# A change to a kernel

A Trainium2 kernel in Tile for eight cores. Each change is traced through the code before it is run; then its result is given, and at the end why.

## The inputs

From the reference program:

~~~python
kernel_name = 'mk_sandwich_d1_jaxref_r8_deb0f5'
~~~

The reference program's inputs, by name, type and shape, before any split over the cores:

~~~text
L0_attn_x: bfloat16 [8, 1024, 128]
L0_attn_Wq: bfloat16 [128, 128]
L0_attn_bq: bfloat16 [128]
L0_attn_Wk: bfloat16 [128, 128]
L0_attn_bk: bfloat16 [128]
L0_attn_Wv: bfloat16 [128, 128]
L0_ffn_w1_w: bfloat16 [512, 128]
L0_ffn_w1_s: bfloat16 [512]
L0_ffn_w2_w: bfloat16 [512, 128]
L0_ffn_w2_s: bfloat16 [512]
L0_ffn_h1_w: bfloat16 [512, 512]
L0_ffn_h1_s: bfloat16 [512]
L0_ffn_h2_w: bfloat16 [512, 512]
L0_ffn_h2_s: bfloat16 [512]
L0_ffn_w3_w: bfloat16 [128, 512]
L0_ffn_w3_s: bfloat16 [128]
~~~

## The kernel

This version passes the check below.

~~~python
import numpy as np
import ml_dtypes
from concourse import mybir
BF = mybir.dt.bfloat16
F32 = mybir.dt.float32
AF = mybir.ActivationFunctionType
OP = mybir.AluOpType
ET = mybir.EngineType
GAMMA = 0.96875
EPS = 1e-5
def input_shard_spec():
    return {"L0_attn_x": (("core_a", "core_b", "hbm"), None, None)}
def kernel(tc, ins, outs):
    nc = tc.nc
    PE, ACT, DVE, POOL = nc.tensor, nc.scalar, nc.vector, nc.gpsimd
    out = outs[0]
    x_d = ins["L0_attn_x"][0]
    p = np.arange(128)
    pos = 2 * p[:, None] + np.arange(2)[None, :]
    colpos = pos.T.reshape(256)
    g = np.float64(GAMMA)
    causal = (colpos[None, None, :] >= pos[:, :, None]).reshape(128, 512)
    idc_np = np.concatenate([np.eye(128), np.eye(128) - 1.0 / 128.0], axis=1)
    idc_d = nc.inline_tensor(idc_np.astype(ml_dtypes.bfloat16), name="idc")
    msk_d = nc.inline_tensor(causal.astype(ml_dtypes.bfloat16), name="msk")
    cst_d = nc.inline_tensor(np.concatenate([g ** pos, EPS * g ** (-2.0 * pos)], axis=1).astype(np.float32), name="cst")
    with (
        tc.sbuf_pool(name="const", bufs=1) as cp,
        tc.sbuf_pool(name="work", bufs=4) as wp,
        tc.psum_pool(name="pmm", bufs=5) as pmm,
        tc.psum_pool(name="pac", bufs=1) as pac,
        tc.manual_schedule(engines={ET.PE, ET.Activation, ET.DVE, ET.Pool}),
    ):
        def mm():
            return pmm.tile([128, 512], F32, name="mm")
        every = [cp.tile([128, 8, 2, 128], BF, name=f"every{q}") for q in range(4)]
        x_sb = cp.tile([128, 8, 128], BF, name="x_sb")
        xv = x_d.rearrange("(q p t) h -> p q t h", q=4, p=128)
        xs = x_sb[:].rearrange("p (q t) h -> p q t h", t=2)
        wn = cp.tile([128, 3, 128], BF, name="wn")
        xT = [cp.tile([128, 1, 512], BF, name=f"xT{h}") for h in range(2)]
        idc = cp.tile([128, 2, 128], BF, name="idc")
        msk = cp.tile([128, 512], BF, name="msk")
        cst = cp.tile([128, 4], F32, name="cst")
        brep = cp.tile([128, 2, 128], BF, name="brep")
        srow = cp.tile([17, 128], BF, name="srow")
        w12T = cp.tile([128, 2, 512], BF, name="w12T")
        hT = [cp.tile([128, 4, 512], BF, name=f"hT{i}") for i in range(2)]
        w3n = cp.tile([128, 512], BF, name="w3n")
        sy = nc.sync
        sy.dma_start(out=wn[:, 0, :], in_=ins["L0_attn_Wq"][:, :])
        POOL.dma_start(out=idc[:], in_=idc_d[:, :].rearrange("p (a b) -> p a b", a=2))
        sy.dma_start(out=xs[:, 0:2], in_=xv[:, 0:2])
        sy.dma_start(out=wn[:, 1, :], in_=ins["L0_attn_Wk"][:, :])
        sy.dma_start_transpose(out=xT[0][:], in_=x_d[0:512, :])
        POOL.dma_start(out=wn[:, 2, :], in_=ins["L0_attn_Wv"][:, :])
        POOL.dma_start(out=brep[:, 1, :], in_=ins["L0_attn_bk"].rearrange("(o h) -> o h", o=1).broadcast_to([128, 128]))
        POOL.dma_start(out=brep[:, 0, :], in_=ins["L0_attn_bq"].rearrange("(o h) -> o h", o=1).broadcast_to([128, 128]))
        sy.dma_start(out=msk[:], in_=msk_d[:, :])
        POOL.dma_start(out=cst[:], in_=cst_d[:, :])
        sy.dma_start(out=xs[:, 2:4], in_=xv[:, 2:4])
        sy.dma_start_transpose(out=xT[1][:], in_=x_d[512:1024, :])
        sy.dma_start_transpose(out=w12T[:, 0:1, :], in_=ins["L0_ffn_w1_w"][:, :])
        sy.dma_start_transpose(out=w12T[:, 1:2, :], in_=ins["L0_ffn_w2_w"][:, :])
        for i, n in enumerate(("w1_s", "w2_s", "h1_s", "h2_s")):
            POOL.dma_start(out=srow[4 * i:4 * i + 4, :], in_=ins["L0_ffn_" + n].rearrange("(m p) -> m p", m=4))
        POOL.dma_start(out=srow[16:17, :], in_=ins["L0_ffn_w3_s"].rearrange("(m p) -> m p", m=1))
        sy.dma_start_transpose(out=hT[0][:], in_=ins["L0_ffn_h1_w"][:, :])
        sy.dma_start(out=w3n[:], in_=ins["L0_ffn_w3_w"][:, :])
        sy.dma_start_transpose(out=hT[1][:], in_=ins["L0_ffn_h2_w"][:, :])
        ID, CE = idc[:, 0, :], idc[:, 1, :]
        GPOS, EPSG = cst[:, 0:2], cst[:, 2:4]
        mh = cp.tile([128, 4], F32, name="mh")
        epst = cp.tile([128, 1], F32, name="epst")
        jk = cp.tile([128, 4], F32, name="jk")
        DVE.memset(epst[:], EPS)
        DVE.memset(mh[:], -0.5)
        ACT.activation(jk[:, 0:1], epst[:], AF.Sqrt)
        def rstd_act(dst, var, bias):
            sd = wp.tile([128, 2], F32, name="rs_sd")
            ACT.activation(sd[:], var, AF.Sqrt, bias=bias)
            DVE.reciprocal(dst, sd[:])
            return sd
        def rstd_pool(dst, var, eps_add=None):
            n = var.shape[1]
            if eps_add is not None:
                tmp = wp.tile([128, 2], F32, name="rs_tmp")
                POOL.tensor_scalar(tmp[:, :n], var, eps_add[0], eps_add[1], OP.mult, OP.add)
                var = tmp[:, :n]
            POOL.tensor_tensor(dst, var, mh[:, :n], OP.pow)
        wT = cp.tile([128, 3, 128], BF, name="wT")
        w1 = cp.tile([128, 3, 128], BF, name="w1")
        ps_w = [None, None]
        def prep_stage1():
            ps_w[0] = mm()
            for i in range(2):
                PE.matmul(ps_w[0][:, 128 * i:128 * i + 128], lhsT=wn[:, i, :], rhs=ID, start=True, stop=True)
            ACT.activation(w1[:, 0:2].rearrange("p a b -> p (a b)"), ps_w[0][:, :256], AF.Copy)
        def prep_stage2():
            ps_w[1] = mm()
            PE.matmul(ps_w[1][:, 0:256], lhsT=CE, rhs=w1[:, 0:2].rearrange("p a b -> p (a b)"), start=True, stop=True)
            ACT.activation(wT[:, 0:2].rearrange("p a b -> p (a b)"), ps_w[1][:, :256], AF.Copy)
        def prep_v1():
            PE.matmul(ps_w[0][:, 256:384], lhsT=wn[:, 2, :], rhs=CE, start=True, stop=True)
            ACT.activation(w1[:, 2, :], ps_w[0][:, 256:384], AF.Copy)
        def prep_v2():
            PE.matmul(ps_w[1][:, 256:384], lhsT=CE, rhs=w1[:, 2, :], start=True, stop=True)
            ACT.activation(wT[:, 2, :], ps_w[1][:, 256:384], AF.Copy)
        x1 = cp.tile([128, 8, 128], F32, name="x1")
        x1nT = [cp.tile([128, 512], BF, name=f"x1nT{h}") for h in range(2)]
        Sps = pac.tile([128, 128], F32, name="Sps")
        pa = pac.tile([128, 4, 128], F32, name="pa")
        tps = pac.tile([128, 4, 256], BF, name="tps")
        Q = [dict() for _ in range(4)]
        def T(q, key, shape, dt=F32):
            Q[q][key] = t = cp.tile(shape, dt, name=f"{key}_{q}")
            return t
        def stats(q, key, src):
            st = wp.tile([128, 2, 6], F32, name=key + "_st")
            ag = T(q, key, [128, 2, 2])
            for t in range(2):
                DVE.bn_stats(st[:, t, :], src[:, 2 * q + t, :])
            for t in range(2):
                DVE.bn_aggr(ag[:, t, :], st[:, t, :])
        def ln1_sd(q):
            sd = T(q, "sd", [128, 2])
            ACT.activation(sd[:], Q[q]["l1"][:, :, 1], AF.Sqrt, bias=epst[:])
        def ln1_diag(q, split):
            dg = T(q, "dg", [128, 2, 128], BF)
            sd = Q[q]["sd"]
            DVE.tensor_scalar(dg[:, 0, :], ID, sd[:, 0:1], None, OP.mult)
            if split:
                ACT.activation(dg[:, 1, :], ID, AF.Copy, scale=sd[:, 1:2])
            else:
                DVE.tensor_scalar(dg[:, 1, :], ID, sd[:, 1:2], None, OP.mult)
        def ln1_small(q):
            var = Q[q]["l1"][:, :, 1]
            vs = T(q, "vs", [128, 2])
            ep = T(q, "ep", [128, 2])
            DVE.scalar_tensor_tensor(vs[:], var, EPS, GPOS, OP.add, OP.mult)
            DVE.reciprocal(vs[:], vs[:])
            DVE.scalar_tensor_tensor(ep[:], var, EPS, EPSG, OP.add, OP.mult)
        def xcols(q, t=None):
            v = xT[q // 2][:, 0, 256 * (q % 2):256 * (q % 2) + 256].rearrange("h (p t) -> h t p", t=2)
            return v if t is None else v[:, t, :]
        def qk_mm(q):
            ps, dg = mm(), Q[q]["dg"]
            Q[q]["pqk"] = ps
            for i, w in enumerate((1, 0)):
                o = ps[:, 256 * i:256 * i + 256]
                PE.matmul(o.rearrange("h (t p) -> h t p", t=2), lhsT=wT[:, w, :], rhs=xcols(q), start=True, stop=False)
                PE.matmul(o, lhsT=brep[:, w, :], rhs=dg[:].rearrange("p a b -> p (a b)"), start=False, stop=True)
        def qk_evac(q, eng=(0, 1)):
            kT, qT = T(q, "kT", [128, 256], BF), T(q, "qT", [128, 256], BF)
            for i, d in enumerate((kT, qT)):
                src = Q[q]["pqk"][:, 256 * i:256 * i + 256]
                if eng[i] == 0:
                    ACT.activation(d[:], src, AF.Copy)
                else:
                    DVE.tensor_copy(d[:], src)
        def kv_mm(q):
            ps = Q[q]["pkv"] = mm()
            for t in range(2):
                o = 256 * t
                if q < 3:
                    PE.matmul(ps[:, o:o + 256], lhsT=xcols(q, t), rhs=wT[:, 1:3, :].rearrange("p a b -> p (a b)"), start=True, stop=False, skip_group_check=True)
                    PE.matmul(ps[:, o:o + 128], lhsT=Q[q]["dg"][:, t, :], rhs=brep[:, 1, :], start=False, stop=True, skip_group_check=True)
                else:
                    PE.matmul(ps[:, o + 128:o + 256], lhsT=xcols(q, t), rhs=wT[:, 2, :], start=True, stop=True)
        def v_evac(q, dve=False):
            v = T(q, "v", [128, 2, 128], BF)
            for t in range(2):
                src, vs = Q[q]["pkv"][:, 256 * t + 128:256 * t + 256], Q[q]["vs"][:, t:t + 1]
                if dve:
                    DVE.tensor_scalar(v[:, t, :], src, vs, None, OP.mult)
                else:
                    ACT.activation(v[:, t, :], src, AF.Copy, scale=vs)
        def kn_evac(q, dve=False):
            kn = T(q, "kn", [128, 2, 128], BF)
            src = Q[q]["pkv"][:].rearrange("p (t a) -> p t a", t=2)[:, :, 0:128]
            sc = float(GAMMA ** (-256 * q))
            if dve:
                DVE.tensor_scalar(kn[:], src, sc, None, OP.mult)
            else:
                ACT.activation(kn[:], src, AF.Copy, scale=sc)
        def scores(q):
            ps = Q[q]["psc"] = mm()
            for t in range(2):
                PE.matmul(ps[:, 256 * t:256 * t + 256], lhsT=Q[q]["kT"][:, 128 * t:128 * t + 128], rhs=Q[q]["qT"][:], start=True, stop=True)
        def mask(q):
            s = T(q, "sc", [128, 2, 256], BF)
            DVE.tensor_tensor(s[:].rearrange("p a b -> p (a b)"), Q[q]["psc"][:], msk[:], OP.mult)
        def state(q):
            for t in range(2):
                PE.matmul(Sps[:], lhsT=Q[q]["kn"][:, t, :], rhs=Q[q]["v"][:, t, :], start=(q == 0 and t == 0), stop=(t == 1), skip_group_check=True)
        def snap(q, dve=False):
            S = T(q, "S", [128, 128], BF)
            sc = float(GAMMA ** (256 * (q + 1)))
            if dve:
                DVE.tensor_scalar(S[:], Sps[:], sc, None, OP.mult)
            else:
                ACT.activation(S[:], Sps[:], AF.Copy, scale=sc)
        def pv(q):
            s, v = Q[q]["sc"], Q[q]["v"]
            for t in range(2):
                cs = slice(128 * t, 128 * t + 128)
                o = pa[:, 2 * (q % 2) + t, :]
                PE.matmul(o, lhsT=s[:, 0, cs], rhs=v[:, 0, :], start=True, stop=False)
                PE.matmul(o, lhsT=s[:, 1, cs], rhs=v[:, 1, :], start=False, stop=(q == 0))
                if q > 0:
                    PE.matmul(o, lhsT=Q[q]["qT"][:, cs], rhs=Q[q - 1]["S"][:], start=False, stop=True)
        def squares(q):
            ss = T(q, "ss", [128, 2])
            junk = wp.tile([128, 128], BF, name="junk")
            for t in range(2):
                ACT.activation(junk[:], pa[:, 2 * (q % 2) + t, :], AF.Square, accum_out=ss[:, t:t + 1])
        def ra(q, pool):
            va, r = T(q, "va", [128, 2]), T(q, "ra", [128, 2])
            DVE.scalar_tensor_tensor(va[:], Q[q]["ss"][:], 1.0 / 128.0, Q[q]["ep"][:], OP.mult, OP.add)
            if pool:
                rstd_pool(r[:], va[:])
            else:
                rstd_act(r[:], va[:], 0.0)
        def resid1(q):
            for t in range(2):
                c = 2 * q + t
                DVE.scalar_tensor_tensor(x1[:, c, :], pa[:, c % 4, :], Q[q]["ra"][:, t:t + 1], x_sb[:, c, :], OP.mult, OP.add)
        def r2(q, pool):
            r = T(q, "r2", [128, 2])
            if pool:
                rstd_pool(r[:], Q[q]["l2"][:, :, 1], (1.0, EPS))
            else:
                return rstd_act(r[:], Q[q]["l2"][:, :, 1], epst[:])
        def xn2(q):
            xn = T(q, "xn", [128, 2, 128], BF)
            for t in range(2):
                DVE.tensor_scalar(xn[:, t, :], x1[:, 2 * q + t, :], Q[q]["l2"][:, t, 0:1], Q[q]["r2"][:, t:t + 1], OP.subtract, OP.mult)
        def xn2_T(q):
            for t in range(2):
                PE.transpose(tps[:, q, 128 * t:128 * t + 128], Q[q]["xn"][:, t, :], ID)
        def xn2_evac(q):
            DVE.tensor_copy(x1nT[q // 2][:, 256 * (q % 2):256 * (q % 2) + 256], tps[:, q, :])
        scol = cp.tile([128, 17], F32, name="scol")
        w3s = cp.tile([128, 512], BF, name="w3s")
        w3T = cp.tile([128, 4, 128], BF, name="w3T")
        def scales():
            ps = mm()
            PE.matmul(ps[:, 0:17], lhsT=srow[:], rhs=idc[0:17, 0, 0:17], start=True, stop=True)
            DVE.tensor_copy(scol[:], ps[:, 0:17])
        def w3_scale():
            DVE.tensor_scalar(w3s[:], w3n[:], scol[:, 16:17], None, OP.mult)
        def w3_T():
            ps = mm()
            for kt in range(4):
                PE.matmul(ps[:, 128 * kt:128 * kt + 128], lhsT=w3s[:, 128 * kt:128 * kt + 128], rhs=CE, start=True, stop=True)
            ACT.activation(w3T[:].rearrange("p a b -> p (a b)"), ps[:], AF.Copy)
        prep_stage1()
        stats(0, "l1", x_sb)
        prep_stage2()
        ln1_sd(0)
        ln1_diag(0, True)
        stats(1, "l1", x_sb)
        qk_mm(0)
        ln1_sd(1)
        qk_evac(0)
        prep_v1()
        prep_v2()
        ln1_diag(1, False)
        ln1_small(0)
        scores(0)
        mask(0)
        kv_mm(0)
        qk_mm(1)
        v_evac(0)
        qk_evac(1)
        kn_evac(0)
        pv(0)
        scores(1)
        ln1_small(1)
        mask(1)
        squares(0)
        kv_mm(1)
        v_evac(1)
        state(0)
        snap(0)
        ra(0, False)
        pv(1)
        resid1(0)
        squares(1)
        stats(0, "l2", x1)
        ra(1, False)
        r2(0, False)
        resid1(1)
        xn2(0)
        xn2_T(0)
        stats(1, "l2", x1)
        kn_evac(1)
        state(1)
        snap(1)
        sd = r2(1, False)
        xn2_evac(0)
        stats(2, "l1", x_sb)
        ln1_sd(2)
        stats(3, "l1", x_sb)
        ln1_sd(3)
        xn2(1)
        xn2_T(1)
        xn2_evac(1)
        ACT.activation(jk[:, 1:2], Q[3]["sd"][:, 0:1], AF.Silu)
        scales()
        with tc.collective(
            replica_groups=[list(range(8))], shared_outs=[e[:] for e in every], sems=4
        ) as cc:
            G = [cp.tile([128, 4, 512], BF, name=f"g{h}") for h in range(2)]
            U1 = [cp.tile([128, 4, 512], BF, name=f"u1{h}") for h in range(2)]
            U2 = [cp.tile([128, 4, 512], BF, name=f"u2{h}") for h in range(2)]
            def scl(i, m):
                return scol[:, 4 * i + m:4 * i + m + 1]
            def gate(h, m):
                p1, p2 = mm(), mm()
                PE.matmul(p1[:], lhsT=w12T[:, 0, 128 * m:128 * m + 128], rhs=x1nT[h][:], start=True, stop=True)
                PE.matmul(p2[:], lhsT=w12T[:, 1, 128 * m:128 * m + 128], rhs=x1nT[h][:], start=True, stop=True)
                sl = wp.tile([128, 512], BF, name="sl")
                ACT.activation(sl[:], p1[:], AF.Silu, scale=scl(0, m))
                DVE.scalar_tensor_tensor(G[h][:, m, :], p2[:], scl(1, m), sl[:], OP.mult, OP.mult)
                if m == 3:
                    ACT.activation(jk[:, 2 + h:3 + h], sl[:, 0:1], AF.Gelu)
            def hidden(i, h, m0, c0=0, n=512):
                src, dst = (G, U1) if i == 0 else (U1, U2)
                ps = [mm(), mm()]
                for kt in range(4):
                    for j in range(2):
                        m = m0 + j
                        PE.matmul(ps[j][:, :n], lhsT=hT[i][:, kt, 128 * m:128 * m + 128], rhs=src[h][:, kt, c0:c0 + n], start=(kt == 0), stop=(kt == 3))
                for j in range(2):
                    m = m0 + j
                    ACT.activation(dst[h][:, m, c0:c0 + n], ps[j][:, :n], AF.Gelu, scale=scl(2 + i, m))
            def w3_mm(q):
                u2 = U2[q // 2]
                pf = Q[q]["pf"] = mm()
                for t in range(2):
                    c = 256 * (q % 2) + 128 * t
                    for kt in range(4):
                        PE.matmul(pf[:, 128 * t:128 * t + 128], lhsT=u2[:, kt, c:c + 128], rhs=w3T[:, kt, :], start=(kt == 0), stop=(kt == 3))
            def fin(q):
                pf = Q[q]["pf"]
                ss, rf = T(q, "ssf", [128, 2]), T(q, "rf", [128, 2])
                junk = wp.tile([128, 128], BF, name="junk")
                for t in range(2):
                    ACT.activation(junk[:], pf[:, 128 * t:128 * t + 128], AF.Square, accum_out=ss[:, t:t + 1])
                rstd_pool(rf[:], ss[:], (1.0 / 128.0, EPS))
                o_sb = T(q, "o", [128, 2, 128], BF)
                for t in range(2):
                    DVE.scalar_tensor_tensor(o_sb[:, t, :], pf[:, 128 * t:128 * t + 128], rf[:, t:t + 1], x1[:, 2 * q + t, :], OP.mult, OP.add)
            def send(q):
                inc = cc.remote_dma_broadcast_einops(every[q][:], Q[q]["o"][:], remote_sem=cc.sems[q], repeat="R p t h -> S p R t h")
                cc.wait_inc(cc.sems[q], inc, acquire=[every[q][:]])
                sy.dma_start(out=out.rearrange("r (q p t) h -> p q r t h", q=4, p=128)[:, q], in_=every[q][:])
            for m in range(4):
                gate(0, m)
            ln1_diag(2, False)
            ln1_diag(3, False)
            ln1_small(2)
            ln1_small(3)
            qk_mm(2)
            qk_evac(2, (1, 1))
            hidden(0, 0, 0)
            kv_mm(2)
            v_evac(2, True)
            scores(2)
            mask(2)
            kn_evac(2, True)
            qk_mm(3)
            qk_evac(3, (1, 1))
            hidden(0, 0, 2)
            kv_mm(3)
            v_evac(3, True)
            scores(3)
            mask(3)
            pv(2)
            state(2)
            snap(2, True)
            squares(2)
            ra(2, True)
            hidden(1, 0, 0)
            pv(3)
            squares(3)
            ra(3, True)
            resid1(2)
            stats(2, "l2", x1)
            r2(2, True)
            resid1(3)
            stats(3, "l2", x1)
            r2(3, True)
            w3_scale()
            w3_T()
            xn2(2)
            hidden(1, 0, 2)
            xn2_T(2)
            xn2_evac(2)
            xn2(3)
            w3_mm(0)
            xn2_T(3)
            xn2_evac(3)
            for m in range(4):
                gate(1, m)
            w3_mm(1)
            fin(0)
            send(0)
            fin(1)
            send(1)
            hidden(0, 1, 0)
            hidden(0, 1, 2)
            hidden(1, 1, 0, 0, 256)
            hidden(1, 1, 2, 0, 256)
            hidden(1, 1, 0, 256, 256)
            w3_mm(2)
            fin(2)
            hidden(1, 1, 2, 256, 256)
            send(2)
            w3_mm(3)
            fin(3)
            send(3)
~~~

## The check

Each version is built for the chip and then run in the instruction-level simulator with its race detector on. The run must end, and the outputs must be finite and agree with the reference within bounds. A version can fail by a data race, a semaphore race, a deadlock, NaN or inf, wrong values, a read of memory that it has not written, or a refusal by the build. The simulator fills memory that was never written with NaN and refuses most reads of bytes that still belong to an earlier tile. Tile gives a tile its slot at its first write; tiles of one tag take their slots in the order in which the code first writes them, while other ready work may be reordered; a deadlock over slots is found when the kernel is built.

## Change 1, to the kernel above

~~~diff
--- before.py
+++ after.py
@@ -20,8 +20,6 @@
     colpos = pos.T.reshape(256)
     g = np.float64(GAMMA)
     causal = (colpos[None, None, :] >= pos[:, :, None]).reshape(128, 512)
-    idc_np = np.concatenate([np.eye(128), np.eye(128) - 1.0 / 128.0], axis=1)
-    idc_d = nc.inline_tensor(idc_np.astype(ml_dtypes.bfloat16), name="idc")
     msk_d = nc.inline_tensor(causal.astype(ml_dtypes.bfloat16), name="msk")
     cst_d = nc.inline_tensor(np.concatenate([g ** pos, EPS * g ** (-2.0 * pos)], axis=1).astype(np.float32), name="cst")
     with (
@@ -48,25 +46,27 @@
         hT = [cp.tile([128, 4, 512], BF, name=f"hT{i}") for i in range(2)]
         w3n = cp.tile([128, 512], BF, name="w3n")
         sy = nc.sync
+        for i, (base, diag) in enumerate(((0.0, 1.0), (-1.0 / 128.0, 127.0 / 128.0))):
+            DVE.memset(idc[:, i, :], base)
+            POOL.affine_select(out=idc[:, i, :], in_=idc[:, i, :], compare_op=OP.not_equal, fill=diag, base=0, pattern=[[-1, 128]], channel_multiplier=1)
         sy.dma_start(out=wn[:, 0, :], in_=ins["L0_attn_Wq"][:, :])
-        POOL.dma_start(out=idc[:], in_=idc_d[:, :].rearrange("p (a b) -> p a b", a=2))
+        sy.dma_start(out=wn[:, 1, :], in_=ins["L0_attn_Wk"][:, :])
         sy.dma_start(out=xs[:, 0:2], in_=xv[:, 0:2])
-        sy.dma_start(out=wn[:, 1, :], in_=ins["L0_attn_Wk"][:, :])
         sy.dma_start_transpose(out=xT[0][:], in_=x_d[0:512, :])
         POOL.dma_start(out=wn[:, 2, :], in_=ins["L0_attn_Wv"][:, :])
         POOL.dma_start(out=brep[:, 1, :], in_=ins["L0_attn_bk"].rearrange("(o h) -> o h", o=1).broadcast_to([128, 128]))
         POOL.dma_start(out=brep[:, 0, :], in_=ins["L0_attn_bq"].rearrange("(o h) -> o h", o=1).broadcast_to([128, 128]))
+        sy.dma_start(out=cst[:], in_=cst_d[:, :])
+        sy.dma_start(out=xs[:, 2:4], in_=xv[:, 2:4])
         sy.dma_start(out=msk[:], in_=msk_d[:, :])
-        POOL.dma_start(out=cst[:], in_=cst_d[:, :])
-        sy.dma_start(out=xs[:, 2:4], in_=xv[:, 2:4])
         sy.dma_start_transpose(out=xT[1][:], in_=x_d[512:1024, :])
         sy.dma_start_transpose(out=w12T[:, 0:1, :], in_=ins["L0_ffn_w1_w"][:, :])
         sy.dma_start_transpose(out=w12T[:, 1:2, :], in_=ins["L0_ffn_w2_w"][:, :])
         for i, n in enumerate(("w1_s", "w2_s", "h1_s", "h2_s")):
             POOL.dma_start(out=srow[4 * i:4 * i + 4, :], in_=ins["L0_ffn_" + n].rearrange("(m p) -> m p", m=4))
         POOL.dma_start(out=srow[16:17, :], in_=ins["L0_ffn_w3_s"].rearrange("(m p) -> m p", m=1))
+        sy.dma_start(out=w3n[:], in_=ins["L0_ffn_w3_w"][:, :])
         sy.dma_start_transpose(out=hT[0][:], in_=ins["L0_ffn_h1_w"][:, :])
-        sy.dma_start(out=w3n[:], in_=ins["L0_ffn_w3_w"][:, :])
         sy.dma_start_transpose(out=hT[1][:], in_=ins["L0_ffn_h2_w"][:, :])
         ID, CE = idc[:, 0, :], idc[:, 1, :]
         GPOS, EPSG = cst[:, 0:2], cst[:, 2:4]
@@ -76,18 +76,18 @@
         DVE.memset(epst[:], EPS)
         DVE.memset(mh[:], -0.5)
         ACT.activation(jk[:, 0:1], epst[:], AF.Sqrt)
+        zt = cp.tile([128, 128], BF, name="zt")
+        DVE.memset(zt[:], 0.0)
         def rstd_act(dst, var, bias):
             sd = wp.tile([128, 2], F32, name="rs_sd")
             ACT.activation(sd[:], var, AF.Sqrt, bias=bias)
             DVE.reciprocal(dst, sd[:])
             return sd
-        def rstd_pool(dst, var, eps_add=None):
-            n = var.shape[1]
-            if eps_add is not None:
-                tmp = wp.tile([128, 2], F32, name="rs_tmp")
-                POOL.tensor_scalar(tmp[:, :n], var, eps_add[0], eps_add[1], OP.mult, OP.add)
-                var = tmp[:, :n]
-            POOL.tensor_tensor(dst, var, mh[:, :n], OP.pow)
+        def rstd_pool(dst, var, eps=None):
+            if eps is not None:
+                POOL.tensor_scalar(dst, var, eps, -0.5, OP.add, OP.pow)
+            else:
+                POOL.tensor_tensor(dst, var, mh[:, :var.shape[1]], OP.pow)
         wT = cp.tile([128, 3, 128], BF, name="wT")
         w1 = cp.tile([128, 3, 128], BF, name="w1")
         ps_w = [None, None]
@@ -115,24 +115,29 @@
         def T(q, key, shape, dt=F32):
             Q[q][key] = t = cp.tile(shape, dt, name=f"{key}_{q}")
             return t
-        def stats(q, key, src):
-            st = wp.tile([128, 2, 6], F32, name=key + "_st")
-            ag = T(q, key, [128, 2, 2])
-            for t in range(2):
-                DVE.bn_stats(st[:, t, :], src[:, 2 * q + t, :])
-            for t in range(2):
-                DVE.bn_aggr(ag[:, t, :], st[:, t, :])
+        def stats(q, key, src, part=3):
+            if part & 1:
+                st = T(q, key + "_st", [128, 2, 6])
+                for t in range(2):
+                    DVE.bn_stats(st[:, t, :], src[:, 2 * q + t, :])
+            if part & 2:
+                st, ag = Q[q][key + "_st"], T(q, key, [128, 2, 2])
+                for t in range(2):
+                    DVE.bn_aggr(ag[:, t, :], st[:, t, :])
+        def dum(n):
+            for _ in range(n):
+                PE.transpose(tps[:, 3, 0:128], zt[:], zt[:])
         def ln1_sd(q):
             sd = T(q, "sd", [128, 2])
             ACT.activation(sd[:], Q[q]["l1"][:, :, 1], AF.Sqrt, bias=epst[:])
-        def ln1_diag(q, split):
+        def ln1_diag(q, where):
             dg = T(q, "dg", [128, 2, 128], BF)
             sd = Q[q]["sd"]
-            DVE.tensor_scalar(dg[:, 0, :], ID, sd[:, 0:1], None, OP.mult)
-            if split:
-                ACT.activation(dg[:, 1, :], ID, AF.Copy, scale=sd[:, 1:2])
-            else:
-                DVE.tensor_scalar(dg[:, 1, :], ID, sd[:, 1:2], None, OP.mult)
+            for t in range(2):
+                if where[t] == "a":
+                    ACT.activation(dg[:, t, :], ID, AF.Copy, scale=sd[:, t:t + 1])
+                else:
+                    (DVE if where[t] == "v" else POOL).tensor_scalar(dg[:, t, :], ID, sd[:, t:t + 1], None, OP.mult)
         def ln1_small(q):
             var = Q[q]["l1"][:, :, 1]
             vs = T(q, "vs", [128, 2])
@@ -228,7 +233,7 @@
         def r2(q, pool):
             r = T(q, "r2", [128, 2])
             if pool:
-                rstd_pool(r[:], Q[q]["l2"][:, :, 1], (1.0, EPS))
+                rstd_pool(r[:], Q[q]["l2"][:, :, 1], EPS)
             else:
                 return rstd_act(r[:], Q[q]["l2"][:, :, 1], epst[:])
         def xn2(q):
@@ -238,8 +243,12 @@
         def xn2_T(q):
             for t in range(2):
                 PE.transpose(tps[:, q, 128 * t:128 * t + 128], Q[q]["xn"][:, t, :], ID)
-        def xn2_evac(q):
-            DVE.tensor_copy(x1nT[q // 2][:, 256 * (q % 2):256 * (q % 2) + 256], tps[:, q, :])
+        def xn2_evac(q, act=False):
+            d = x1nT[q // 2][:, 256 * (q % 2):256 * (q % 2) + 256]
+            if act:
+                ACT.activation(d, tps[:, q, :], AF.Copy)
+            else:
+                DVE.tensor_copy(d, tps[:, q, :])
         scol = cp.tile([128, 17], F32, name="scol")
         w3s = cp.tile([128, 512], BF, name="w3s")
         w3T = cp.tile([128, 4, 128], BF, name="w3T")
@@ -248,41 +257,49 @@
             PE.matmul(ps[:, 0:17], lhsT=srow[:], rhs=idc[0:17, 0, 0:17], start=True, stop=True)
             DVE.tensor_copy(scol[:], ps[:, 0:17])
         def w3_scale():
-            DVE.tensor_scalar(w3s[:], w3n[:], scol[:, 16:17], None, OP.mult)
+            POOL.tensor_scalar(w3s[:], w3n[:], scol[:, 16:17], None, OP.mult)
         def w3_T():
             ps = mm()
             for kt in range(4):
                 PE.matmul(ps[:, 128 * kt:128 * kt + 128], lhsT=w3s[:, 128 * kt:128 * kt + 128], rhs=CE, start=True, stop=True)
-            ACT.activation(w3T[:].rearrange("p a b -> p (a b)"), ps[:], AF.Copy)
+            DVE.tensor_copy(w3T[:].rearrange("p a b -> p (a b)"), ps[:])
+        dum(16)
         prep_stage1()
+        dum(4)
         stats(0, "l1", x_sb)
         prep_stage2()
+        dum(4)
         ln1_sd(0)
-        ln1_diag(0, True)
-        stats(1, "l1", x_sb)
+        stats(1, "l1", x_sb, 1)
+        ln1_diag(0, "va")
+        prep_v1()
+        stats(1, "l1", x_sb, 2)
+        ln1_sd(1)
         qk_mm(0)
-        ln1_sd(1)
+        ln1_small(0)
+        prep_v2()
+        dum(2)
         qk_evac(0)
-        prep_v1()
-        prep_v2()
-        ln1_diag(1, False)
-        ln1_small(0)
+        ln1_diag(1, "vv")
+        kv_mm(0)
         scores(0)
+        qk_mm(1)
+        stats(2, "l1", x_sb)
+        ln1_small(1)
         mask(0)
-        kv_mm(0)
-        qk_mm(1)
         v_evac(0)
-        qk_evac(1)
-        kn_evac(0)
+        qk_evac(1, (0, 0))
+        kv_mm(1)
         pv(0)
         scores(1)
-        ln1_small(1)
         mask(1)
+        kn_evac(0)
         squares(0)
-        kv_mm(1)
+        state(0)
+        ln1_sd(2)
+        ln1_diag(2, "pp")
+        snap(0)
         v_evac(1)
-        state(0)
-        snap(0)
         ra(0, False)
         pv(1)
         resid1(0)
@@ -291,23 +308,26 @@
         ra(1, False)
         r2(0, False)
         resid1(1)
+        stats(3, "l1", x_sb, 1)
         xn2(0)
+        stats(1, "l2", x1)
+        stats(3, "l1", x_sb, 2)
+        qk_mm(2)
         xn2_T(0)
-        stats(1, "l2", x1)
+        xn2_evac(0, True)
         kn_evac(1)
         state(1)
         snap(1)
-        sd = r2(1, False)
-        xn2_evac(0)
-        stats(2, "l1", x_sb)
-        ln1_sd(2)
-        stats(3, "l1", x_sb)
+        r2(1, False)
         ln1_sd(3)
+        ln1_diag(3, "pp")
         xn2(1)
+        kv_mm(2)
         xn2_T(1)
         xn2_evac(1)
         ACT.activation(jk[:, 1:2], Q[3]["sd"][:, 0:1], AF.Silu)
         scales()
+        w3_scale()
         with tc.collective(
             replica_groups=[list(range(8))], shared_outs=[e[:] for e in every], sems=4
         ) as cc:
@@ -316,15 +336,22 @@
             U2 = [cp.tile([128, 4, 512], BF, name=f"u2{h}") for h in range(2)]
             def scl(i, m):
                 return scol[:, 4 * i + m:4 * i + m + 1]
+            hs = cp.tile([128, 8], F32, name="hs")
             def gate(h, m):
                 p1, p2 = mm(), mm()
                 PE.matmul(p1[:], lhsT=w12T[:, 0, 128 * m:128 * m + 128], rhs=x1nT[h][:], start=True, stop=True)
                 PE.matmul(p2[:], lhsT=w12T[:, 1, 128 * m:128 * m + 128], rhs=x1nT[h][:], start=True, stop=True)
-                sl = wp.tile([128, 512], BF, name="sl")
-                ACT.activation(sl[:], p1[:], AF.Silu, scale=scl(0, m))
-                DVE.scalar_tensor_tensor(G[h][:, m, :], p2[:], scl(1, m), sl[:], OP.mult, OP.mult)
-                if m == 3:
-                    ACT.activation(jk[:, 2 + h:3 + h], sl[:, 0:1], AF.Gelu)
+                if h == 0:
+                    sl = wp.tile([128, 512], BF, name="sl")
+                    ACT.activation(sl[:], p1[:], AF.Silu, scale=scl(0, m))
+                    DVE.scalar_tensor_tensor(G[h][:, m, :], p2[:], scl(1, m), sl[:], OP.mult, OP.mult)
+                    if m == 3:
+                        ACT.activation(jk[:, 2:3], sl[:, 0:1], AF.Gelu)
+                else:
+                    th = wp.tile([128, 512], F32, name="th")
+                    ACT.activation(th[:], p1[:], AF.Tanh, scale=hs[:, m:m + 1])
+                    DVE.scalar_tensor_tensor(th[:], th[:], 1.0, p2[:], OP.add, OP.mult)
+                    DVE.scalar_tensor_tensor(G[h][:, m, :], p1[:], hs[:, 4 + m:5 + m], th[:], OP.mult, OP.mult)
             def hidden(i, h, m0, c0=0, n=512):
                 src, dst = (G, U1) if i == 0 else (U1, U2)
                 ps = [mm(), mm()]
@@ -347,8 +374,8 @@
                 ss, rf = T(q, "ssf", [128, 2]), T(q, "rf", [128, 2])
                 junk = wp.tile([128, 128], BF, name="junk")
                 for t in range(2):
-                    ACT.activation(junk[:], pf[:, 128 * t:128 * t + 128], AF.Square, accum_out=ss[:, t:t + 1])
-                rstd_pool(rf[:], ss[:], (1.0 / 128.0, EPS))
+                    ACT.activation(junk[:], pf[:, 128 * t:128 * t + 128], AF.Square, scale=float(128.0 ** -0.5), accum_out=ss[:, t:t + 1])
+                rstd_pool(rf[:], ss[:], EPS)
                 o_sb = T(q, "o", [128, 2, 128], BF)
                 for t in range(2):
                     DVE.scalar_tensor_tensor(o_sb[:, t, :], pf[:, 128 * t:128 * t + 128], rf[:, t:t + 1], x1[:, 2 * q + t, :], OP.mult, OP.add)
@@ -356,54 +383,53 @@
                 inc = cc.remote_dma_broadcast_einops(every[q][:], Q[q]["o"][:], remote_sem=cc.sems[q], repeat="R p t h -> S p R t h")
                 cc.wait_inc(cc.sems[q], inc, acquire=[every[q][:]])
                 sy.dma_start(out=out.rearrange("r (q p t) h -> p q r t h", q=4, p=128)[:, q], in_=every[q][:])
-            for m in range(4):
-                gate(0, m)
-            ln1_diag(2, False)
-            ln1_diag(3, False)
+            POOL.tensor_scalar(hs[:, 0:4], scol[:, 0:4], 0.5, None, OP.mult)
+            POOL.tensor_tensor(hs[:, 4:8], hs[:, 0:4], scol[:, 4:8], OP.mult)
+            gate(0, 0)
+            qk_evac(2, (1, 1))
+            gate(0, 1)
+            scores(2)
+            gate(0, 2)
+            mask(2)
             ln1_small(2)
+            v_evac(2, True)
+            gate(0, 3)
+            qk_mm(3)
             ln1_small(3)
-            qk_mm(2)
-            qk_evac(2, (1, 1))
             hidden(0, 0, 0)
-            kv_mm(2)
-            v_evac(2, True)
-            scores(2)
-            mask(2)
+            pv(2)
+            squares(2)
+            qk_evac(3, (1, 1))
             kn_evac(2, True)
-            qk_mm(3)
-            qk_evac(3, (1, 1))
-            hidden(0, 0, 2)
             kv_mm(3)
             v_evac(3, True)
             scores(3)
             mask(3)
-            pv(2)
+            ra(2, True)
             state(2)
             snap(2, True)
-            squares(2)
-            ra(2, True)
-            hidden(1, 0, 0)
+            hidden(0, 0, 2)
             pv(3)
             squares(3)
             ra(3, True)
             resid1(2)
             stats(2, "l2", x1)
             r2(2, True)
+            hidden(1, 0, 0)
             resid1(3)
             stats(3, "l2", x1)
             r2(3, True)
-            w3_scale()
-            w3_T()
             xn2(2)
-            hidden(1, 0, 2)
             xn2_T(2)
             xn2_evac(2)
+            w3_T()
+            hidden(1, 0, 2)
             xn2(3)
-            w3_mm(0)
             xn2_T(3)
             xn2_evac(3)
             for m in range(4):
                 gate(1, m)
+            w3_mm(0)
             w3_mm(1)
             fin(0)
             send(0)
~~~

### Trace

1. Hunks in order.
 - (a) `idc_np`/`idc_d` are dropped; `idc` (SBUF, bf16, [128,2,128]) is now built by `DVE.memset` plus `POOL.affine_select`.
 - (b) Loads are reordered; `cst` moves to `sy`.
 - (c) `zt` is new; `rstd_pool` is rewritten as add-then-pow.
 - (d) `stats` is split by `part`, with `l1_st`/`l2_st` now per-q tiles of `cp`; `dum` transposes zeros into `tps[:, 3, 0:128]`; `ln1_diag` takes a letter per t.
 - (e) `r2` passes `EPS`; `xn2_evac` gains an ACT path; `w3_scale` goes to POOL and the `w3_T` copy to DVE.
 - (f) The order before the collective changes; `qk_mm(2)` and `kv_mm(2)` move ahead of it, holding tag `mm`.
 - (g) `hs` is new; `gate(1, m)` uses Tanh and `th` (tag of `wp`).
 - (h) `fin` scales inside Square.
 - (i) The order inside the collective changes; `w3_mm(0)` moves after the gates. Semaphores and `send` are untouched.

2. `idc`. The select evaluates `0 + 1*p - j`, with `not_equal` against zero: off the diagonal the input stays, on it `fill` goes in. i=0 gives base 0 and diagonal 1. i=1 gives -1/128 and 127/128, the diagonal of `np.eye(128) - 1.0/128.0`. Both values are exact in bf16 (127/128 needs seven significant bits). POOL touches only SBUF. Each half is memset before its select in the code, and Tile orders DVE to POOL. The bytes equal those of the dropped constant.

3. Loads. `wn[:, 1, :]`, `cst`, `xs[:, 2:4]`, `msk` and `w3n` each still have one writer, with the same shapes and no cast. `cst` is F32 on both sides, so an SP issue is legal. The order of transposes on `sy` is still xT0, xT1, w12T twice, hT0, hT1: one stream. Closed.

4. `dum`: are `zt` and `tps` sound? `DVE.memset(zt[:], 0.0)` precedes `dum(16)`. Input and output are both bf16, the rule for a transpose into PSUM. With `zt` as identity the product is zero, and finite. Unit step and an even run of 128 put each element at its own address. A transpose clears the bits of the whole bank, but `tps` fills its bank alone (4*256*2 = 2048 bytes) and nothing accumulates there. `xn2_T(3)` rewrites all of `tps[:, 3, :]` before `xn2_evac(3)`, so the zeros are never consumed. The dummies share PE's queue with one another, and matmuls complete in order there.

5. `rstd_pool`. `tensor_scalar(dst, var, eps, -0.5, OP.add, OP.pow)` gives (var+eps)^-0.5, as before. In `fin`, `scale=128**-0.5` inside Square makes the accumulated sum the mean, so (mean+EPS)^-0.5 matches the old (1/128, EPS) form. Operands are SBUF F32 of two columns. The call without eps, in `ra(2)` and `ra(3)`, keeps `mh[:, :2]`.

6. `stats` halves. `stats(1, "l1", x_sb, 1)` creates `Q[1]["l1_st"]`; part 2 reads it under that name before `ln1_sd(1)`. For q=3, part 1 comes after `resid1(1)`, part 2 after `stats(1, "l2", x1)`, and `ln1_sd(3)` later. The names `l1_st_q` and `l2_st_q` are distinct, so one buffer per tag is no wait.

7. Slots of `mm`: can more than five be live? The passing code held `pf` of q=0 across eight gate tiles with five buffers, so a slot is taken from whatever is free, not in rotation. By hand:
 - The two `ps_w` plus `pqk0` make 3. `prep_v1`, `prep_v2` and `qk_evac(0)` end them.
 - `pkv0`, `psc0` and `pqk1` make 3. `mask(0)` and `qk_evac(1)` leave `pkv0`.
 - `pkv1` and `psc1` make 3; `mask(1)` and `kn_evac(0)` leave `pkv1`.
 - `pqk2` makes 2; `kn_evac(1)` leaves 1; `pkv2` makes 2; `scales` makes 3 briefly.
 - `gate(0, 0)`: `pqk2`, `pkv2`, p1 and p2 make 4. `qk_evac(2)` drops one.
 - `gate(0, 2)`: `pkv2`, `psc2`, p1 and p2 make 4.
 - `hidden(0, 0, 0)`: `pkv2`, `pqk3` and two make 4. `qk_evac(3)` and `kn_evac(2)` drop both.
 - `pkv3` and `psc3` follow; then at most two from gates or hidden; then `pf0`, `pf1`.

 The maximum is 4 of 5. Each release stands earlier in the code than the write that could need it, so no engine waits on its own later instruction. PSUM banks stay 5+3 = 8.

8. New order: does each read follow its writer?
 - `kv_mm(0)` reads `wT[:, 2]`, from `prep_v2` just above, and `dg_0`.
 - `v_evac(0)`, `v_evac(1)`, `v_evac(2)` and `v_evac(3)` each follow the `ln1_small` of their q.
 - `state(0)` follows `kn_evac(0)` and `v_evac(0)`; `pv(1)` follows `snap(0)` and `v_evac(1)`.
 - `qk_mm(2)` follows `ln1_diag(2, "pp")`, which follows `ln1_sd(2)` and `stats(2)`.
 - `pv(2)` follows `mask(2)`, `v_evac(2)` and `snap(1)`. `pv(3)` follows `snap(2, True)`, `mask(3)` and `v_evac(3)`.
 - `ra(2)` follows `squares(2)`; `resid1(2)` follows `ra(2)`.
 - `w3_T` follows `w3_scale`; `w3_mm(0)` follows `w3_T` and `hidden(1, 0, 2)`.

 All resolve under the right name.

9. `pa` and `Sps`. `pv(2)` overwrites `pa[:, 0:2]` after `resid1(0)` read it. `pv(3)` writes `pa[:, 2:4]` while `pa[:, 0:2]` awaits `resid1(2)`; `start=True` clears bits, not data, and every group of `pv(2)` has ended, so those sums stand. The `Sps` chain over q=0,1,2 has one start and no other matmul in its bank, and each `snap` is traced after the state of its q and before any later state. Collisions of ACT, DVE and PE on a bank are kept apart by Tile's tracking of pairs of engines on one bank, which covers the new ACT read of `tps` beside `xn2_T(1)`.

10. `gate(1, m)`. With z = s1*p1, `hs[:, 0:4]` = s1/2 and `hs[:, 4:8]` = s1*s2/2. The first DVE line gives (tanh(z/2)+1)*p2; the second multiplies by p1*s1*s2/2. The result is silu(z)*s2*p2, as before. `scol[:, 0:4]` is w1_s and `scol[:, 4:8]` is w2_s by the `srow` loop, so the scales match. The Trainium skill's PSUM page allows VectorE one tensor input from PSUM: each line has one (`p2`, then `p1`), the other being `th` in SBUF. DVE reads `p1` only after `th`, so after ACT's read. `hs` is written by POOL before any gate.

11. POOL operands: is PSUM touched? `ln1_diag(…, "pp")` uses `ID`, `sd`, `dg`; `w3_scale` uses `w3n`, `scol`, `w3s`; `hs` uses `scol`. All are SBUF. The skill's GPSIMD page warns that consecutive Pool instructions do not synchronise the cores, but `hs[:, 4:8]` reads only partitions its own core wrote, and Tile places the waits. `th` adds 4*2 KiB of SBUF, small beside a sum far below the limit.

12. Weighing. No fault was found. `manual_schedule` follows the code order, which is consistent with every dependency followed. The riskiest new access is `pkv2`, held across the gates; it is closed by `kn_evac(2, True)` with at most four live tiles. The builder's acceptance of `affine_select` with a bf16 fill, of add-then-pow on POOL, and of a zero identity is not shown and leaves some doubt. The forecast is a pass.

Verdict before the run: it passes the check (chance of passing: 88 in 100).

### Result

The version was refused by the build.

~~~text
AssertionError: tensor_scalar on nc.gpsimd: op0=add and op1=pow must each be one of bypass, add, subtract, mult, max, min, is_equal, is_gt, is_ge, is_le, is_lt, the Pool engine's TENSOR_SCALAR op set (neuron-cc: NCC_IXCG966 "Instruction engine check failed (Pool)"; a bit-vector op pair is a Vector-engine-only form there, NCC_IBIR766). not_equal and the bit-vector ops run on nc.vector.tensor_scalar; divide, pow, mod and abs_max on neither engine's tensor_scalar
~~~

## Trying a fix

The build refuses `tensor_scalar` on `nc.gpsimd` with op0=add and op1=pow: `pow` is outside that instruction's op set, on the Vector engine too. The only such line is `POOL.tensor_scalar(dst, var, eps, -0.5, OP.add, OP.pow)`, which change 1 put into `rstd_pool`; `r2` with `pool` true and `fin` both reach it. Step 5 checked its arithmetic, and step 12 left its acceptance open. The repair must supply (var+eps)^-0.5 with legal operations: one Pool add of `eps` into a temporary, then the `tensor_tensor` power with `mh`, a form the passing kernel used. Mending `rstd_pool` serves every caller and keeps the root on POOL and the new scale in `fin`. The other Pool `tensor_scalar` lines, in `ln1_diag`, `w3_scale` and `hs`, use `mult` alone.

~~~diff
--- before.py
+++ after.py
@@ -85,8 +85,10 @@
             return sd
         def rstd_pool(dst, var, eps=None):
+            n = var.shape[1]
             if eps is not None:
-                POOL.tensor_scalar(dst, var, eps, -0.5, OP.add, OP.pow)
-            else:
-                POOL.tensor_tensor(dst, var, mh[:, :var.shape[1]], OP.pow)
+                tmp = wp.tile([128, 2], F32, name="rs_tmp")
+                POOL.tensor_scalar(tmp[:, :n], var, eps, None, OP.add)
+                var = tmp[:, :n]
+            POOL.tensor_tensor(dst, var, mh[:, :n], OP.pow)
         wT = cp.tile([128, 3, 128], BF, name="wT")
         w1 = cp.tile([128, 3, 128], BF, name="w1")
~~~

The add is in the listed set, and the `tensor_tensor` power stands in the passing kernel, so this refusal should go. `rs_tmp` brings back a tag of four small SBUF buffers; each is read by the very next Pool instruction, so no slot wait can close a cycle. The refusal may have hidden another one: `affine_select` in bf16, or the zero identity in `dum`. That doubt is moderate, and a pass is expected. Chance of passing: 80 in 100.

The patched version passed the check.

The run confirms that the refusal is gone and that it hid no second fault that the check reports; the patched version was not run on a chip. The patch cures the fault, since the refused pair no longer occurs, and adds no more order than the split needs. It gives up the fusion of add and power in `rstd_pool`. The other hunks passed together, and no run tested them singly.

## Why change 1 failed

An ALU op is accepted per instruction and engine: the message allows `pow` on neither engine's `tensor_scalar`, whatever the operands or their values. Before the change the lines were protected by their form: the `tensor_scalar` in `rstd_pool` used only `OP.mult, OP.add`, and the power ran as `tensor_tensor` against `mh`, filled with -0.5. Calls without `eps`, from `ra(2, True)` and `ra(3, True)`, still take that form.

On a chip. The build refuses this version, so no program exists and nothing reaches a chip.

The trace in hindsight. Step 5 went wrong. It took the arithmetic, memory and shape of the fused line as enough, and never asked whether the Pool `tensor_scalar` takes `pow`. Step 11 looked at Pool operands for PSUM and for order between the cores, not at the ops themselves, and left this call out of its list. Step 12 named add-then-pow as unshown and still forecast a pass.

The printed code held a warning: the old `rstd_pool` kept `mh` filled with -0.5, so that the power ran as `tensor_tensor` even in the calls that added no `eps`. That detour suggests that `pow` was not available as a scalar op, without proving it; the message gives the list. Of the other two doubts in step 12, the bf16 `affine_select` and the zero identity, neither stopped the patched version.

Step 7 holds: its 3 at `psc1` counts the `pkv0` left over from the line above, and the maximum is 4 of 5.

To carry over. When a change puts an ALU op into another instruction or onto another engine, as here by fusing two GPSIMD instructions into one `tensor_scalar`, check each ALU op against the set that instruction accepts on that engine, since an op that passes in `tensor_tensor` (here `pow`) may be refused in `tensor_scalar`.
